# A change to a kernel

A Trainium2 kernel in raw Bass. Each change is traced through the code before it is run; then its result is given, and at the end why.

## The inputs

From the reference program:

~~~python
kernel_name = 'mk_gnn_preln_d4_gnn_r8_54a30b'
~~~

The reference program's inputs, by name, type and shape:

~~~text
x: float32 [6250, 128]
src: int32 [200000]
dst: int32 [200000]
edge_attr_32: float32 [200000, 32]
edge_attr_50: float32 [200000, 50]
edge_weight: float32 [200000]
node_vec1: float32 [6250, 1]
L0_gnn_W1: float32 [128, 128]
L0_gnn_W2: float32 [128, 128]
L0_gnn_w_ih: float32 [384, 256]
L0_gnn_w_hh: float32 [384, 128]
L0_gnn_b_ih: float32 [384]
L0_gnn_b_hh: float32 [384]
L1_gnn_W1: float32 [128, 128]
L1_gnn_b1: float32 [128]
L1_gnn_g1: float32 [128]
L1_gnn_bt1: float32 [128]
L1_gnn_W2: float32 [128, 128]
L1_gnn_b2: float32 [128]
L1_gnn_g2: float32 [128]
L1_gnn_bt2: float32 [128]
L2_gnn_We1: float32 [288, 256]
L2_gnn_be1: float32 [256]
L2_gnn_We2: float32 [256, 128]
L2_gnn_be2: float32 [128]
L2_gnn_g_msg: float32 [128]
L2_gnn_b_msg: float32 [128]
L2_gnn_Wn1: float32 [256, 256]
L2_gnn_bn1: float32 [256]
L2_gnn_Wn2: float32 [256, 128]
L2_gnn_bn2: float32 [128]
L2_gnn_g_node: float32 [128]
L2_gnn_b_node: float32 [128]
L3_gnn_mlp_w1: float32 [128, 50]
L3_gnn_mlp_b1: float32 [128]
L3_gnn_mlp_w2: float32 [128, 128]
L3_gnn_mlp_b2: float32 [128]
L3_gnn_lin1_w: float32 [128, 128]
L3_gnn_lin2_w: float32 [128, 128]
L3_gnn_lin2_b: float32 [128]
~~~

## The kernel

This version passes the check below. Parts that the changes do not touch are left out, as marked.

~~~python
from contextlib import ExitStack
import numpy as np
import concourse.bass as bass
from concourse import mybir
F32 = mybir.dt.float32
I32 = mybir.dt.int32
BF16 = mybir.dt.bfloat16
ALU = mybir.AluOpType
ACT = mybir.ActivationFunctionType
AX_X = mybir.AxisListType.X
P = 128
N = 6250
# ... lines 13 to 15 left out
BUCKETS = -(-N // P)
# ... lines 17 to 37 left out
GRP = 2
HALF = P // GRP
GROUPS = BUCKETS * P // GRP
KEYS = BUCKETS * GRP
NBATCH = -(-(ET + GROUPS - 1) // HALF)
CELLS = NBATCH * HALF
LG = CELLS // P
LP = 4
RING = 6
CP = 8
CB = HALF // CP
NOH = 4
NOH0 = 2
CQ = CP // 2
HALVES = HALF // CQ
TG = 3
# ... lines 54 to 64 left out
TGS = -(-BUCKETS // TG)
# ... lines 66 to 70 left out
def over_quads(eng, *steps):
    def turn(i, b):
        for step, lag in steps:
            at = i + (b - lag) // NB
            if not isinstance(at, int) or 0 <= at < NI:
# ... lines 76 to 85 left out
        self.sem, self.names = sem, names.split()
# ... lines 87 to 92 left out
def build(nc, a, out_x):
    es = ExitStack()
    def sb(name, shape, dt=F32, ctx=None):
        return (ctx or es).enter_context(nc.sbuf_tensor(name, shape, dt))
# ... lines 97 to 99 left out
    def sem(name):
        stage_sems.append(nc.alloc_semaphore(name))
        return stage_sems[-1]
# ... lines 103 to 121 left out
    adj_save = dram("adj_save", (NBATCH, P, HALF * KEYS), BF16)
    with es:
# ... lines 124 to 126 left out
        iota = numbers[:, 0:P]
# ... lines 128 to 153 left out
        def stage_lists(key_tab, lo_tab, w_tab, rel_tab, dst_tab, first_row):
            NL = 2 * TK + RK
            columns = (range(0, TK), range(TK, 2 * TK), range(2 * TK, NL))
            with ExitStack() as ctx:
# ... lines 158 to 185 left out
                slots = sb("l_slots", [LG, 2, GRP, HALF], F32, ctx)
                rels = sb("l_rels", [LG, 2, GRP, HALF], F32, ctx)
# ... lines 188 to 194 left out
                loaded, x_in, consts, vec = sem("l_loaded"), sem("l_x_in"), sem("l_consts"), sem("l_vec")
# ... lines 196 to 209 left out
                with nc.Block() as block:
# ... lines 211 to 240 left out
                    def _(g):
                        g.iota(numbers[:, :], [[1, GRP * P]], 0, 0, allow_small_or_imprecise_dtypes=True).then_inc(consts, 1)
                        for at in columns:
                            g.iota(tno[:, at.start:at.stop], [[P, len(at)]], 0, 1, allow_small_or_imprecise_dtypes=True).then_inc(consts, 1)
                        g.iota(number[:, :], [[1, P]], 0, P, allow_small_or_imprecise_dtypes=True).then_inc(consts, 1)
                        g.memset(ident[:, :], 0.0).then_inc(consts, 1)
                        g.memset(earlier[:, :], 1.0).then_inc(consts, 1)
                        g.wait_ge(consts, 7)
                        g.affine_select(out=ident[:, :], in_=ident[:, :], compare_op=ALU.not_equal, fill=1.0, base=0,
                                        pattern=[[-1, P]], channel_multiplier=1).then_inc(consts, 1)
                        g.affine_select(out=earlier[:, :], in_=earlier[:, :], compare_op=ALU.is_gt, fill=0.0, base=0,
                                        pattern=[[1, LG]], channel_multiplier=-1).then_inc(consts, 1)
                        g.memset(one[:, :], 1.0).then_inc(consts, 1)
                        g.wait_ge(tiles_known, 1)
                        for k, (which, g0, m) in enumerate(groups):
                            if k >= RING:
                                g.wait_ge(turned, before[k - RING + 1])
                            if which == 2:
                                at = 2 * LG + g0
                                g.indirect_dma_start(ends[:, k % RING, :, :, :].rearrange("p j k e -> p (j k e)"), None,
                                                     a["edge_ends"].rearrange("(r q) w -> r (q w)", q=RQ),
                                                     bass.IndirectOffsetOnAxis(ap=tix_i[:, at:at + 1], axis=0)).then_inc(ends_in[k % RING], 16)
                                continue
                            for j in range(m):
                                at = which * LG + g0 + j
                                g.indirect_dma_start(ends[:, k % RING, j, :, :].rearrange("p k e -> p (k e)"), None, a["edge_ends"],
                                                     bass.IndirectOffsetOnAxis(ap=tix_i[:, at:at + 1], axis=0)).then_inc(ends_in[k % RING], 16)
# ... lines 268 to 270 left out
                    def _(v):
# ... lines 272 to 284 left out
                        v.wait_ge(consts, 10)
# ... lines 286 to 293 left out
                        for k, (oh, w) in enumerate(((ohg, LG), (ohr, P))):
                            v.tensor_tensor(oh[:, :, :], part[:, k, :].unsqueeze(2).to_broadcast([P, NL, w]),
                                            numbers[:, 0:w].unsqueeze(1).to_broadcast([P, NL, w]), ALU.is_equal).then_inc(oh_made, 1)
# ... lines 297 to 345 left out
                        for k, (which, g0, m) in enumerate(groups):
# ... lines 347 to 368 left out
                            v.tensor_scalar(here[:, 0, 0:m, :], rel[:, 0:m, :], 0.0, None, ALU.is_equal)
                            then(v.tensor_scalar(here[:, 1, 0:m, :], rel[:, 0:m, :], 1.0, None, ALU.is_equal))
# ... lines 371 to 376 left out
                    def _(pe):
# ... lines 378 to 382 left out
                        pe.wait_ge(consts, 10)
# ... lines 384 to 405 left out
                    def _(s):
                        s.wait_ge(small_turned, 1)
                        s.copy(rel_tab[:, :, :].rearrange("p k g -> p (k g)"), ps_small[:, 0:2 * LG])
                        s.copy(dst_tab[:, :, :].rearrange("p k g -> p (k g)"), ps_small[:, 2 * LG:4 * LG])
# ... lines 410 to 414 left out
                        for k, (which, g0, m) in enumerate(groups):
                            for j in range(m):
# ... lines 417 to 419 left out
                                if which == 1:
                                    s.copy(edge_tab[:, :, cols], pt[at % 4][:, 0:3 * P].rearrange("p (k t) -> p k t", k=3)).then_inc(taken, 1)
                                    continue
                                if which == 2:
# ... lines 424 to 426 left out
                                    s.copy(run_tab[:, 0, here_n, j], pt[at % 4][:, 0:P])
                                    s.copy(run_tab[:, 1:3, here_n, j].bitcast(F32), pt[at % 4][:, P:3 * P].rearrange("p (k t) -> p k t", k=2)).then_inc(taken, 1)
                                    continue
                                s.copy(key_tab[:, cols], pt[at % 4][:, 0:P])
                                s.copy(lo_tab[:, cols], pt[at % 4][:, P:2 * P])
                                s.copy(w_tab[:, cols], pt[at % 4][:, 2 * P:3 * P]).then_inc(taken, 1)
        def buckets_of(eng, n):
            word = eng.value_load(bucket_row[0:1, bass.ds(n, 1)], min_val=0, max_val=(1 << 28) - 1)
# ... lines 435 to 469 left out
        def first_bucket(eng, row, n):
            return eng.value_load(row[0:1, bass.ds(n, 1)], min_val=0, max_val=NT - GRP)
        def place_hot(v, oh, rel_tab, g, k):
            return v.tensor_scalar(oh[:, k, :], numbers[:, :], rel_tab[:, k, bass.ds(g, 1)], None, ALU.is_equal)
        def rev_in_x():
            return x.rearrange("p t d -> p (t d)")[:, 0:(NT - 1) * (D + 1)].rearrange("p (t d) -> p t d", t=NT - 1)
        def run_bucket(eng, n, e):
            word = eng.value_load(run_row[0:1, bass.ds(RPB // 2 * n + e // 2, 1)], min_val=0, max_val=(1 << 14) - 1)
            return nc.s_assert_within(eng.snap((word >> (7 * (e % 2))) & 127), 0, BUCKETS - 1,
                                      skip_runtime_bounds_check_because="buckets are held to this range when the words are made")
        def stage_gru_sums(fwd, key_tab, lo_tab, w_tab, dst_tab):
            with ExitStack() as ctx:
                A = sb("g_A", [P, 2, KEYS, HALF], F32, ctx)
                AT = sb("g_AT", [P, 2, TG * P], F32, ctx)
                koh = sb("g_koh", [P, 2, 2, KEYS, CQ], BF16, ctx)
                kw = sb("g_kw", [P, NOH0, CP, KEYS], F32, ctx)
                loh = sb("g_loh", [P, NOH0, CP, P], F32, ctx)
                number = sb("g_number", [P, KEYS, CQ], BF16, ctx)
                hrow = sb("g_hrow", [P, 2, D + 1], F32, ctx)
                runs = sb("g_runs", [P, 2, 3, RD], I32, ctx)
                G = sb("g_G", [P, GR, RQ, D + 1], F32, ctx)
                Gw = sb("g_Gw", [P, 2, RQ, D + 2], F32, ctx)
                roh = sb("g_roh", [P, 2, RQ, P], F32, ctx)
                rev = rev_in_x()
                ps_cell = [ps(f"g_ps_cell{k}", ctx) for k in range(2)]
                ps_turn = [ps(f"g_ps_turn{k}", ctx) for k in range(2)]
                ps_rev = [ps(f"g_ps_rev{k}", ctx) for k in range(2)]
                ps_run = [ps(f"g_ps_run{k}", ctx) for k in range(2)]
                consts, koh_made, oh_ready, built, evacd = (sem(f"g_{k}") for k in ("consts", "koh_made", "oh_ready", "built", "evacd"))
                turned, at_ready, rev_made, rev_added, applied = (sem(f"g_{k}") for k in ("turned", "at_ready", "rev_made", "rev_added", "applied"))
                away, weighted, run_made, added = (sem(f"g_{k}") for k in ("away", "weighted", "run_made", "added"))
                gathered = [sem(f"g_gathered{b}") for b in range(2)]
                runs_in = [sem(f"g_runs_in{b}") for b in range(2)]
                rows_in = [sem(f"g_rows_in{b}") for b in range(GR)]
                def known(n):
                    return not isinstance(n, int) or 0 <= n < NBATCH
                def reversed_at(s):
                    return [(-2, TGS - 2), (-2, TGS - 1)] if s == 0 else [(-1, s - 1)]
                def tiles_of(k):
                    return range(TG * k, min(TG * (k + 1), BUCKETS))
                def over_bodies(eng, body):
                    over_batches(eng, body, peeled=2)
                    for bb in range(2):
                        body(NBATCH // 2, bb)
                with nc.Block() as block:
                    @block.sync
                    def _(sp):
                        def load(i, bb):
                            n = 2 * i + bb
                            if not (isinstance(n, int) and n < 2):
                                sp.wait_ge(weighted, RPB * (n - 1))
                            sp.dma_start(runs[:, bb, :, :], run_save[:, :, bass.ds(n * RD, RD)]).then_inc(runs_in[bb], 16)
                        over_batches(sp, load)
                    @block.gpsimd
                    def _(g):
                        g.iota(number[:, :, :], [[1, KEYS], [0, CQ]], 1, 0, allow_small_or_imprecise_dtypes=True).then_inc(consts, 1)
                        g.memset(hrow[:, :, D:D + 1], 1.0).then_inc(consts, 1)
                        g.memset(G[:, :, :, D:D + 1], 1.0).then_inc(consts, 1)
                        g.memset(Gw[:, :, :, D + 1:D + 2], 1.0).then_inc(consts, 1)
                        for n in range(NBATCH):
                            g.wait_ge(runs_in[n % 2], 16 * (n // 2 + 1))
                            for e in range(RPB):
                                m = RPB * n + e
                                if m >= GR:
                                    g.wait_ge(weighted, m - GR + 1)
                                for q in range(RQ):
                                    g.indirect_dma_start(G[:, e % GR, q, 0:D], None, table,
                                                         bass.IndirectOffsetOnAxis(ap=runs[:, n % 2, 0, RQ * e + q:RQ * e + q + 1], axis=0)
                                                         ).then_inc(rows_in[e % GR], 16)
                                if e == RPB - GR:
                                    if n >= 2:
                                        g.wait_ge(rev_made, TGS * (n - 1))
                                    g.indirect_dma_start(hrow[:, n % 2, 0:D], None, table,
                                                         bass.IndirectOffsetOnAxis(ap=dst_tab[:, n % 2, n // 2:n // 2 + 1], axis=0)
                                                         ).then_inc(gathered[n % 2], 16)
                        for b in range(2):
                            g.wait_ge(gathered[b], 16 * (NBATCH // 2))
                    @block.vector
                    def _(v):
                        v.memset(rev[:, :, :], 0.0).then_inc(rev_added, 2)
                        v.memset(fwd[:, :, :], 0.0).then_inc(added, 1)
                        v.wait_ge(rev_added, 2)
                        v.wait_ge(added, 1)
                        v.wait_ge(consts, 4)
                        def add_rev(n, s):
                            for back, k in reversed_at(s):
                                m = n + back
                                if not known(m):
                                    continue
                                at = tiles_of(k)
                                v.wait_ge(rev_made, TGS * m + k + 1)
                                if not (isinstance(m, int) and m == 0):
                                    v.wait_ge(rev_added, TGS * (m - 1) + k + 3)
                                v.tensor_tensor(rev[:, at.start:at.stop, :], rev[:, at.start:at.stop, :],
                                                ps_rev[(back + n_parity[0] + k) % 2][:, 0:len(at) * (D + 1)].rearrange("p (t d) -> p t d", t=len(at)),
                                                ALU.add).then_inc(rev_added, 1)
                        n_parity = [0]
                        def add_run(n, s):
                            if s not in ADD_AT:
                                return
                            back, e = ADD_AT[s]
                            if not known(n + back):
                                return
                            m = RPB * (n + back) + e
                            at = bass.ds(run_bucket(v, n + back, e), 1)
                            v.wait_ge(run_made, m + 1)
                            v.wait_ge(added, m + 1)
                            v.tensor_tensor(fwd[:, at, :], fwd[:, at, :], ps_run[e % 2][:, 0:D + 2].rearrange("p (o d) -> p o d", o=1),
                                            ALU.add).then_inc(added, 1)
                        def one_hots(c, b):
                            v.wait_ge(built, 2 * c + 2)
                            cells = bass.ds(c * CP, CP)
# ... lines 582 to 594 stand in the diff
                                n_then, s = (n, 2 * cc - 4) if cc >= 2 else (n - 1, 2 * cc + HALVES - 4)
                                n_parity[0] = bb if cc >= 2 else 1 - bb
                                add_rev(n_then, s)
                                add_run(n_then, s)
                                if known(n):
                                    one_hots(CB * n + cc, cc)
                                add_rev(n_then, s + 1)
                                add_run(n_then, s + 1)
                        over_bodies(v, body)
                    @block.scalar
                    def _(s):
                        s.wait_ge(consts, 4)
                        def make_run_oh(i, n, bb, e):
                            m = RPB * n + e
                            if e == 0:
                                s.wait_ge(runs_in[bb], 16 * (i + 1))
                            if not (isinstance(m, int) and m < 2):
                                s.wait_ge(run_made, m - 1)
                            for q in range(RQ):
                                last = s.activation(roh[:, e % 2, q, :], iota, ACT.Abs, bias=runs[:, bb, 1, RQ * e + q:RQ * e + q + 1].bitcast(F32), scale=-1.0)
                            last.then_inc(away, 1)
                            s.wait_ge(away, m + 1)
                            s.activation(roh[:, e % 2, :, :], roh[:, e % 2, :, :], ACT.Relu, bias=1.0, scale=-1.0)
                        def weigh_run(n, bb, e):
# ... lines 619 to 623 left out
                        def body(i, bb):
                            n = 2 * i + bb
                            for q in range(HALVES):
                                if known(n):
                                    s.wait_ge(built, HALVES * n + q + 1 + 2 * NOH0)
                                    if q == 0 and known(n - 2):
                                        s.wait_ge(applied, n - 1)
                                    s.copy(A[:, bb, :, q * CQ:(q + 1) * CQ], ps_cell[q % 2][:, 0:CQ * KEYS].rearrange("p (c k) -> p k c", k=KEYS)).then_inc(evacd, 1)
                                m = n - 1
                                if known(m):
                                    for k in (q,) if q < HALVES - 1 else (q, q + 1):
                                        g = TGS * m + k
                                        w = len(tiles_of(k)) * P
                                        b = (1 - bb + k) % 2
                                        s.wait_ge(turned, g + 1)
                                        if not (isinstance(g, int) and g < 2):
                                            s.wait_ge(rev_made, g - 1)
                                        s.copy(AT[:, b, 0:w], ps_turn[b][:, 0:w]).then_inc(at_ready, 1)
                                if known(n):
                                    if q in OH_AT:
                                        make_run_oh(i, n, bb, OH_AT[q])
                                    if q in SCALE_AT:
                                        weigh_run(n, bb, SCALE_AT[q])
                        over_bodies(s, body)
                    @block.tensor
                    def _(pe):
                        pe.sem_inc(built, 2 * NOH0)
                        pe.sem_inc(evacd, 2)
                        pe.sem_inc(at_ready, 2)
                        def make_cells(n, q):
                            g = HALVES * n + q
                            if q % 2 == 0:
                                pe.wait_ge(oh_ready, CB * n + q // 2 + 1)
                            pe.wait_ge(evacd, g + 1)
                            for r in range(CQ):
                                b, cell = q // 2 % NOH0, q % 2 * CQ + r
                                last = pe.matmul(ps_cell[q % 2][:, r * KEYS:(r + 1) * KEYS], loh[:, b, cell, :], kw[:, b, cell, :], start=True, stop=True)
# ... lines 661 to 671 left out
                        def turn(m, b, k):
# ... lines 673 to 676 left out
                            for t, hi in enumerate(tiles_of(k)):
                                last = pe.transpose(ps_turn[(b + k) % 2][:, t * P:(t + 1) * P],
                                                    A[:, b, GRP * hi:GRP * (hi + 1), :].rearrange("p j c -> p (j c)"), ident[:, :])
                            last.then_inc(turned, 1)
                        def sum_run(n, e):
                            m = RPB * n + e
                            pe.wait_ge(weighted, m + 1)
                            if not (isinstance(m, int) and m < 2):
# ... lines 685 to 688 left out
                        def body(i, bb):
                            n = 2 * i + bb
                            for q in range(HALVES):
                                if known(n):
                                    make_cells(n, q)
                                for back, k in reversed_at(q):
                                    if known(n + back):
                                        backward(n + back, (bb + back) % 2, i - 1 if back == -2 or bb == 0 else i, k)
                                if known(n - 1):
# ... lines 698 to 701 left out
                                if known(n) and q in RUN_AT:
                                    sum_run(n, RUN_AT[q])
                        over_bodies(pe, body)
        def chunk(c):
            return bass.ds(c * CT, CT)
        def spread(ap):
            return ap.unsqueeze(2).to_broadcast([P, CT, D])
        def across(ap):
            return ap.unsqueeze(1).to_broadcast([P, CT, D])
# ... lines 711 to 715 left out
        def stage_gru_nodes(fwd):
            with ExitStack() as ctx:
# ... lines 718 to 733 left out
                ps_turn = [ps(f"u_ps_turn{k}", ctx) for k in range(3)]
# ... lines 735 to 750 left out
                with nc.Block() as block:
# ... lines 752 to 764 left out
                    def _(pe):
                        def turn(c):
# ... lines 767 to 770 left out
                            for k in range(3):
                                for t in range(count(c)):
                                    rows = nodes[:, c % 2, k, t, :] if k < 2 else hin[:, CT * c + t, :]
                                    last = pe.transpose(ps_turn[k][:, t * P:(t + 1) * P], rows, ident[:, :])
# ... lines 775 to 813 left out
                    def _(v):
                        def means(c):
                            if c >= 2:
                                v.wait_ge(turned, c - 1)
                            for k, rows in enumerate((fwd, rev)):
                                v.tensor_tensor(nodes[:, c % 2, k, 0:count(c), :], rows[:, tiles_in(c), 0:D],
                                                inv[:, k, tiles_in(c)].unsqueeze(2).to_broadcast([P, count(c), D]), ALU.mult).then_inc(means_ready, 1)
# ... lines 821 to 889 left out
                    def _(s):
                        def take(c):
# ... lines 892 to 895 left out
                            for k in range(3):
                                last = s.copy(fm[:, c % 2, k, 0:cols(c)], ps_turn[k][:, 0:cols(c)])
# ... lines 898 to 915 left out
        def stage_cf_table(h):
            with ExitStack() as ctx:
# ... lines 918 to 920 left out
                ps_turn = [ps(f"t3_ps_turn{k}", ctx) for k in range(2)]
# ... lines 922 to 928 left out
                with nc.Block() as block:
# ... lines 930 to 938 left out
                    def _(pe):
                        def turn(c):
                            if c >= 2:
                                pe.wait_ge(fm_ready, c - 1)
                            for t in range(count(c)):
                                last = pe.transpose(ps_turn[c % 2][:, t * P:(t + 1) * P], h[:, QT * c + t, 0:D], ident[:, :])
# ... lines 945 to 957 left out
                    def _(s):
                        for c in range(NQ):
# ... lines 960 to 962 left out
                            s.copy(fm[:, c % 2, 0:cols(c)], ps_turn[c % 2][:, 0:cols(c)]).then_inc(fm_ready, 1)
# ... lines 964 to 970 left out
        def stage_gcn_rows(name, acc, parts, w_name, dis, h=None, y=None, bn=None):
            with ExitStack() as ctx:
# ... lines 973 to 976 left out
                ps_turn = [ps(f"{name}_ps_turn{k}", ctx) for k in range(2)]
# ... lines 978 to 985 left out
                with nc.Block() as block:
# ... lines 987 to 991 left out
                    def _(pe):
                        pe.wait_ge(loaded, 16)
                        def turn(c):
                            if c >= 2:
                                pe.wait_ge(fm_ready, c - 1)
                            for t in range(CT):
                                last = pe.transpose(ps_turn[c % 2][:, t * P:(t + 1) * P], h[:, c * CT + t, 0:D], ident[:, :])
# ... lines 999 to 1030 left out
                    def _(s):
                        for n in range(NCH + 3):
                            if n < NCH:
                                if n >= 2:
                                    s.wait_ge(product, n - 1)
                                if h is not None:
                                    s.wait_ge(turned, n + 1)
                                    s.copy(fm[:, n % 2, :], ps_turn[n % 2][:, :]).then_inc(fm_ready, 1)
# ... lines 1039 to 1041 left out
                            if 0 <= c < NCH:
                                s.wait_ge(scaled, c + 1)
                                s.copy(parts[:, at(c), 0, :], acc[:, at(c), :]).then_inc(part1, 1)
                            c = n - 2
                            if 0 <= c < NCH:
                                s.wait_ge(rest1, c + 1)
                                s.copy(parts[:, at(c), 1, :], rest[:, c % 2, 0:many(c), :]).then_inc(part2, 1)
                            c = n - 3
                            if c >= 0:
                                s.wait_ge(rest2, c + 1)
                                s.copy(parts[:, at(c), 2, :], last_rest[:, c % 2, 0:many(c), :])
        def stage_adj_sums(name, acc, parts, rel_tab, first_row, key_tab, lo_tab):
            with ExitStack() as ctx:
                A = sb(f"{name}_A", [P, 2, KEYS, HALF], BF16, ctx)
                koh = sb(f"{name}_koh", [P, NOH, 2, KEYS, CP // 2], BF16, ctx)
                loh = sb(f"{name}_loh", [P, NOH, 2, P, CP // 2], BF16, ctx)
                number = sb(f"{name}_number", [P, P, CP // 2], BF16, ctx)
# ... lines 1059 to 1063 left out
                numbered, oh_ready, built = sem(f"{name}_numbered"), sem(f"{name}_oh_ready"), sem(f"{name}_built")
# ... lines 1065 to 1067 left out
                with nc.Block() as block:
                    @block.gpsimd
                    def _(g):
                        g.iota(number[:, :, :], [[1, P], [0, CP // 2]], 0, 0, allow_small_or_imprecise_dtypes=True).then_inc(numbered, 1)
                    @block.sync
                    def _(sp):
                        def store(i, bb):
                            sp.wait_ge(evacd, CB * (2 * i + bb + 1) + 2)
                            sp.dma_start(adj_save[bass.ds(2 * i + bb, 1)].rearrange("o p k -> p (o k)"),
# ... lines 1077 to 1081 left out
                    def _(v):
# ... lines 1083 to 1088 left out
                        def add_up(i, bb):
                            n = 2 * i + bb
                            at = bass.ds(first_bucket(v, first_row, n), GRP)
# ... lines 1092 to 1095 left out
                        def one_hots(i, bb):
                            n = 2 * i + bb
                            for cc in range(CB):
                                c = CB * n + cc
                                b = cc % NOH
                                v.wait_ge(built, c + 1)
                                for tab, oh, k0, many in ((lo_tab, loh, 0, P), (key_tab, koh, 1, KEYS)):
                                    last = v.tensor_tensor(
                                        oh[:, b, :, :, :],
                                        tab[:, bass.ds(c * CP, CP)].rearrange("p (u r) -> p u r", u=2).unsqueeze(2).to_broadcast([P, 2, many, CP // 2]),
                                        number[:, k0:k0 + many, :].unsqueeze(1).to_broadcast([P, 2, many, CP // 2]), ALU.is_equal)
                                last.then_inc(oh_ready, 1)
                                if cc == 2 and not (isinstance(n, int) and n < 3):
                                    add_up(i - 1 - (1 - bb), 1 - bb)
                                if cc == 3 and not (isinstance(n, int) and n < 2):
                                    reduce(i - 1, bb)
                        v.sem_inc(added, 1)
                        over_batches(v, one_hots, peeled=2)
# ... lines 1114 to 1118 left out
                    def _(s):
                        def take_cells(i, bb):
                            n = 2 * i + bb
                            for cc in range(CB):
                                c = CB * n + cc
                                s.wait_ge(built, c + 1 + NOH)
                                if cc == 0 and not (isinstance(n, int) and n < 2):
                                    s.wait_ge(applied, n - 1)
                                    s.wait_ge(stored[bb], 16 * i)
                                for u in range(2):
                                    c0 = cc * CP + u * (CP // 2)
                                    last = s.copy(A[:, bb, :, c0:c0 + CP // 2],
                                                  ps_cell[cc % 2][u][:, 0:CP // 2 * KEYS].rearrange("p (c k) -> p k c", k=KEYS))
# ... lines 1132 to 1134 left out
                    def _(pe):
# ... lines 1136 to 1150 left out
                        def cells(i, bb):
                            n = 2 * i + bb
                            for cc in range(CB):
                                c = CB * n + cc
                                pe.wait_ge(oh_ready, c + 1)
                                pe.wait_ge(evacd, c + 1)
                                for u in range(2):
                                    for r in range(CP // 2):
                                        last = pe.matmul(ps_cell[cc % 2][u][:, r * KEYS:(r + 1) * KEYS], loh[:, cc % NOH, u, :, r],
                                                         koh[:, cc % NOH, u, :, r], start=True, stop=True)
                                last.then_inc(built, 1)
                                if cc and not (isinstance(n, int) and n == 0):
                                    if cc == 1:
                                        pe.wait_ge(evacd, CB * n + 2)
                                        pe.wait_ge(reduced, n)
                                    apply(1 - bb, range(7 * (cc - 1), 7 * cc))
                                if cc == 5 and not (isinstance(n, int) and n < 2):
                                    place(n - 2, bb)
                        def last_one():
                            pe.wait_ge(evacd, CB * NBATCH + 2)
# ... lines 1171 to 1174 left out
                        over_batches(pe, cells, last_one)
        def stage_adj_again(name, acc, parts, rel_tab, first_row):
            AB = 4
            with ExitStack() as ctx:
                A = sb(f"{name}_A", [P, AB, KEYS, HALF], BF16, ctx)
# ... lines 1180 to 1186 left out
                with nc.Block() as block:
# ... lines 1188 to 1194 left out
                    def _(v):
                        def add_up(n):
                            at = bass.ds(first_bucket(v, first_row, n), GRP)
# ... lines 1198 to 1232 left out
        def stage_gcn_norm(name, acc, dis, y, bn, par_name):
            with ExitStack() as ctx:
# ... lines 1235 to 1239 left out
                ps_turn = ps(f"{name}_ps_turn", ctx)
# ... lines 1241 to 1244 left out
                with nc.Block() as block:
# ... lines 1246 to 1249 left out
                    def _(pe):
                        T.start(pe)
                        with pe.Fori(0, NCH) as c:
                            pe.wait_ge(*V.now("cur", c))
                            pe.wait_ge(*S.before("y", c))
                            for t in range(CT):
                                last = pe.transpose(ps_turn[:, t * P:(t + 1) * P], cur[:, t, :], ident[:, :])
# ... lines 1257 to 1277 left out
                    def _(s):
                        S.start(s)
                        s.wait_ge(loaded, 16)
                        with s.Fori(0, NCH) as c:
                            s.wait_ge(*T.now("turned", c))
                            s.activation(y[:, bass.ds(c * CH, CH)], ps_turn[:, :], ACT.Identity, bias=par[:, 0:1]).then_inc(S.sem, 1)
# ... lines 1284 to 1321 left out
        def stage_dis(dis):
            root, known = sem("root"), sem("known")
            with nc.Block() as block:
                @block.scalar
                def _(s):
                    s.wait_ge(known, 1)
                    s.activation(dis[:, :], dis[:, :], ACT.Sqrt).then_inc(root, 1)
                @block.vector
                def _(v):
                    v.tensor_scalar(dis[:, :], deg[:, :, 1], 1.0, None, ALU.add).then_inc(known, 1)
                    v.wait_ge(root, 1)
                    v.reciprocal(dis[:, :], dis[:, :])
        def stage_mp_tables(h, own):
            with ExitStack() as ctx:
# ... lines 1336 to 1339 left out
                ps_turn = [ps(f"m_ps_turn{k}", ctx) for k in range(2)]
# ... lines 1341 to 1348 left out
                with nc.Block() as block:
                    @block.sync
                    def _(sp):
                        loader(sp, loaded, [(w[:, :, :], a["l2_we1n"]), (be1[:, :], a["l2_be1"].to_broadcast([P, 2 * D]))])
                        sp.dma_start(own[BN:P, :, :], a["l2_we1e"].unsqueeze(1).to_broadcast([DE2, NBK, 2 * D])).then_inc(saved, 16)
# ... lines 1354 to 1364 left out
                    def _(pe):
                        def turn(c):
                            if c >= 2:
                                pe.wait_ge(fm_ready, c - 1)
                            for t in range(QT):
                                last = pe.transpose(ps_turn[c % 2][:, t * P:(t + 1) * P], h[:, QT * c + t, :], ident[:, :])
# ... lines 1371 to 1390 left out
                    def _(v):
                        v.wait_ge(loaded, 32)
                        for c in range(NQ):
                            v.wait_ge(dst_made, c + 1)
                            for k in range(len(buckets_in(c)) // 2):
                                last = v.tensor_tensor(own[0:BN, QB * c + 2 * k:QB * c + 2 * k + 2, :],
                                                       ps_dst[c % 2 * 2 + k][0:BN, :].rearrange("p (t d) -> p t d", t=2),
                                                       be1[0:BN, :].unsqueeze(1).to_broadcast([BN, 2, 2 * D]), ALU.add)
                            last.then_inc(own_ready, 1)
                    @block.scalar
                    def _(s):
                        def take_turned(c):
# ... lines 1403 to 1406 left out
                            s.copy(fm[:, c % 2, :], ps_turn[c % 2][:, 0:QN]).then_inc(fm_ready, 1)
                        take_turned(0)
                        for c in range(NQ):
# ... lines 1410 to 1414 left out
                            s.copy(rows[:, c % 2, 0:2, :].rearrange("p t d -> p (t d)"), ps_src[0][:, :])
                            s.copy(rows[:, c % 2, 2, :], ps_src[1][:, 0:2 * D]).then_inc(rows_ready, 1)
        def stage_mp_edges(edge_tab, own, hid):
            with ExitStack() as ctx:
# ... lines 1419 to 1424 left out
                ps_turn = [ps(f"p_ps_turn{k}", ctx) for k in range(2)]
                ps_pre = [ps(f"p_ps_pre{k}", ctx) for k in range(4)]
                ps_sum = [ps(f"p_ps_sum{k}", ctx) for k in range(2)]
                rel_ready, gidx_ready, away, oh_ready = (sem(f"p_{k}") for k in ("rel_ready", "gidx_ready", "away", "oh_ready"))
# ... lines 1429 to 1433 left out
                with nc.Block() as block:
                    @block.sync
                    def _(sp):
                        def load(i, b):
                            n = NB * i + b
                            at = [sp.value_load(tile_row[0:1, bass.ds(i * U + H * b + q, 1)], min_val=0, max_val=(ET - 1) * P) for q in range(H)]
                            sp.wait_ge(product, n + 1)
                            sp.nop(nofuse=True)
                            for q in range(H):
                                sp.dma_start(lhs[BN:P, b, q, :], a["edge32"][:, bass.ds(at[q], P)]).then_inc(edges_in[b], 16)
                        over_quads(sp, (load, 0))
                    @block.gpsimd
                    def _(g):
                        def gather(i, b):
                            g.wait_ge(gidx_ready, NB * i + b + 1)
                            g.nop(nofuse=True)
                            for q in range(H):
                                g.indirect_dma_start(G[:, H * b + q, :], None, table2,
                                                     bass.IndirectOffsetOnAxis(ap=gidx[:, b, q:q + 1], axis=0)).then_inc(gathered[b], 16)
                        over_quads(g, (gather, 0))
                    @block.vector
                    def _(v):
# ... lines 1456 to 1464 left out
                        def add_up(i, b):
                            n = NB * i + b
                            bucket = buckets_of(v, n)
                            for q in range(H):
                                at = bass.ds(bucket[q], 1)
# ... lines 1470 to 1476 left out
                    def _(s):
                        def one_hot(i, b):
                            n = NB * i + b
                            s.wait_ge(summed, 2 * n + 2)
                            s.copy(gidx[:, b, :], edge_tab[:, 0, bass.ds(i * U + H * b, H)]).then_inc(gidx_ready, 1)
                            s.copy(rel[:, b, :], edge_tab[:, 1, bass.ds(i * U + H * b, H)]).then_inc(rel_ready, 1)
                            s.wait_ge(rel_ready, n + 1)
                            for q in range(H):
                                last = s.activation(oh[:, b, q, :], iota[:, 0:BN], ACT.Abs, bias=rel[:, b, q:q + 1], scale=-1.0)
                            last.then_inc(away, 1)
                            s.wait_ge(away, n + 1)
                            s.activation(oh[:, b, :, :], oh[:, b, :, :], ACT.Relu, bias=1.0, scale=-1.0).then_inc(oh_ready, 1)
                        def take_ohT(i, b):
# ... lines 1490 to 1492 left out
                            s.copy(lhs[0:BN, b, :, :].rearrange("p q e -> p (q e)"), ps_turn[b % 2][0:BN, :]).then_inc(ohT_ready, 1)
# ... lines 1494 to 1501 left out
                    def _(pe):
                        pe.sem_inc(summed, 2 * NB)
                        pe.sem_inc(product, NB)
                        def turn_oh(i, b):
                            n = NB * i + b
                            pe.wait_ge(oh_ready, n + 1)
                            pe.wait_ge(ohT_ready, n + 1)
                            for q in range(H):
                                last = pe.transpose(ps_turn[b % 2][0:BN, q * P:(q + 1) * P], oh[:, b, q, :], ident[:, :])
                            last.then_inc(turned, 1)
                        def products(i, b):
# ... lines 1513 to 1517 left out
                            for q in range(H):
                                last = pe.matmul(ps_pre[b % 2 * 2 + q // 2][:, q % 2 * 2 * D:(q % 2 + 1) * 2 * D], lhs[:, b, q, :],
                                                 own[:, bass.ds(bucket[q], 1), :].rearrange("p o d -> p (o d)"), start=True, stop=True)
# ... lines 1521 to 1531 left out
        def stage_mp_nodes(hid):
            with ExitStack() as ctx:
# ... lines 1534 to 1573 left out
                def rows_of(c, ap):
                    return ap.unsqueeze(1).to_broadcast([P, count(c), D])
                def per_node(c, ap):
                    return ap[:, tiles_in(c)].unsqueeze(2).to_broadcast([P, count(c), D])
                def flat(c, ap):
                    return ap[:, tiles_in(c), :].rearrange("p t d -> p (t d)")
                with nc.Block() as block:
                    @block.sync
                    def _(sp):
                        loader(sp, loaded, [
                            (we2[:, :, :], a["l2_we2"]), (be2[:, :], a["l2_be2"].to_broadcast([P, D])), (wn1[:, :, :], a["l2_wn1"]),
                            (bn1[:, :], a["l2_bn1"]), (wn2[:, :, :], a["l2_wn2"]),
                            (rowp[:, :, :], a["l2_rows"].unsqueeze(0).to_broadcast([P, 5, D])), (mask[:, :], a["mask"])])
# ... lines 1587 to 1752 left out
                    def _(s):
                        def take_hidT(c):
# ... lines 1755 to 1757 left out
                            for k in range(2):
                                last = s.copy(hidT[:, c % 2, k, 0:cols(c)], ps_a[c % 2][k][:, 0:cols(c)])
# ... lines 1760 to 1768 left out
                        def take_aggT(c):
# ... lines 1770 to 1772 left out
                            s.copy(aggT[:, c % 2, 0:cols(c)], ps_t[c % 2][:, 0:cols(c)]).then_inc(aggT_ready, 1)
# ... lines 1774 to 1826 left out
        def stage_cf_edges(edge_tab, acc, fac):
            with ExitStack() as ctx:
# ... lines 1829 to 1846 left out
                cur_ready, gidx_ready, oh_ready = sem("c_cur_ready"), sem("c_gidx_ready"), sem("c_oh_ready")
# ... lines 1848 to 1853 left out
                with nc.Block() as block:
                    @block.sync
                    def _(sp):
# ... lines 1857 to 1859 left out
                        def load(i, b):
                            n = NB * i + b
                            at = [sp.value_load(tile_row[0:1, bass.ds(i * U + H * b + q, 1)], min_val=0, max_val=(ET - 1) * P) for q in range(H)]
                            sp.wait_ge(linear, n + 1)
                            sp.nop(nofuse=True)
                            for q in range(H):
                                sp.dma_start(ed[0:DE3, b, q * P:(q + 1) * P], a["edge50"][:, bass.ds(at[q], P)]).then_inc(edges_in[b], 16)
                        over_quads(sp, (load, 0))
                    @block.gpsimd
                    def _(g):
# ... lines 1870 to 1874 left out
                        def gather(i, b):
                            g.wait_ge(gidx_ready, NB * i + b + 1)
                            g.nop(nofuse=True)
                            for q in range(H):
                                g.indirect_dma_start(G[:, H * b + q, :], None, table,
                                                     bass.IndirectOffsetOnAxis(ap=gidx[:, b, q:q + 1], axis=0)).then_inc(gathered[b], 16)
                        over_quads(g, (gather, 0))
                    @block.vector
                    def _(v):
# ... lines 1884 to 1894 left out
                        def one_hot(i, b):
                            n = NB * i + b
                            v.wait_ge(cur_ready, n + 1)
                            for q in range(H):
                                last = v.tensor_scalar(oh[:, b, q, :], iota[:, 0:BN], cur[:, b, q, 0:1], cur[:, b, q, 1:2], ALU.is_equal, ALU.mult)
                            last.then_inc(oh_ready, 1)
# ... lines 1901 to 1905 left out
                        def add_up(i, b):
# ... lines 1907 to 1909 left out
                            for q in range(H):
                                at = bass.ds(bucket[q], 1)
# ... lines 1912 to 1917 left out
                    def _(s):
                        s.wait_ge(loaded, 64)
                        s.preload_act_table_set("natural_log_exp_and_others")
                        def fetch(i, b):
                            n = NB * i + b
                            s.wait_ge(summed, n + 1)
                            s.copy(gidx[:, b, :], edge_tab[:, 0, bass.ds(i * U + H * b, H)]).then_inc(gidx_ready, 1)
                            s.copy(cur[:, b, :, 1], fac[:, bass.ds(i * U + H * b, H)])
                            s.copy(cur[:, b, :, 0], edge_tab[:, 1, bass.ds(i * U + H * b, H)]).then_inc(cur_ready, 1)
                        def softplus(i, b):
# ... lines 1928 to 1930 left out
                            if not (isinstance(n, int) and n < 2):
# ... lines 1932 to 1940 left out
                    def _(pe):
# ... lines 1942 to 1947 left out
                        def line(i, b):
                            n = NB * i + b
                            pe.wait_ge(edges_in[b], 16 * H * (i + 1))
                            if not (isinstance(n, int) and n < 2):
# ... lines 1952 to 1971 left out
        def stage_cf_nodes(acc):
            with ExitStack() as ctx:
# ... lines 1974 to 1979 left out
                ps_turn = [ps(f"f_ps_turn{k}", ctx) for k in range(2)]
# ... lines 1981 to 1990 left out
                with nc.Block() as block:
# ... lines 1992 to 2009 left out
                    def _(pe):
                        def turn(c):
                            if c >= 2:
                                pe.wait_ge(fm_ready, c - 1)
                            for j, bucket in enumerate(range(QB * c, min(QB * (c + 1), NBK))):
                                last = pe.transpose(ps_turn[c % 2][:, j * BN:(j + 1) * BN], acc[0:BN, bucket, :], ident[0:BN, 0:BN])
# ... lines 2016 to 2045 left out
                    def _(s):
                        def take_turned(c):
# ... lines 2048 to 2050 left out
                            s.copy(fm[:, c % 2, 0:cols(c)], ps_turn[c % 2][:, 0:cols(c)]).then_inc(fm_ready, 1)
# ... lines 2052 to 2060 left out
                            s.activation(p, u, ACT.Relu).then_inc(act_step, 1)
                            s.activation(m, u, ACT.Abs).then_inc(act_step, 1)
                            s.wait_ge(act_step, 4 * c + 2)
                            s.activation(m, m, ACT.Exp, scale=-1.0).then_inc(act_step, 1)
                            s.wait_ge(act_step, 4 * c + 3)
                            s.activation(m, m, ACT.Ln, bias=1.0).then_inc(act_step, 1)
        graph = es.enter_context(ExitStack())
        key_tab = sb("key_tab", [P, CELLS], BF16, graph)
        lo_tab = sb("lo_tab", [P, CELLS], BF16, graph)
        rel_tab = sb("rel_tab", [P, 2, LG], F32, graph)
        first_row = sb("first_row", [1, NBATCH], I32, graph)
        with ExitStack() as l0:
            dst_tab = sb("dst_tab", [P, 2, LG], I32, l0)
            w_tab = sb("w_tab", [P, CELLS], F32, l0)
            stage_lists(key_tab, lo_tab, w_tab, rel_tab, dst_tab, first_row)
            stage_done()
            fwd = sb("fwd", [P, NT, D + 2], F32, l0)
            stage_gru_sums(fwd, key_tab, lo_tab, w_tab, dst_tab)
            stage_done()
            stage_gru_nodes(fwd)
            stage_done()
        with ExitStack() as l1:
            dis = sb("dis", [P, NT], F32, l1)
            bn = sb("bn", [P, 2], F32, l1)
            stage_dis(dis)
            stage_done()
            acc = sb("acc", [P, NT, D], F32, l1)
            with ExitStack() as first:
# ... lines 2089 to 2095 left out
                stage_adj_sums("a1", acc, parts, rel_tab, first_row, key_tab, lo_tab)
# ... lines 2097 to 2142 left out
def laid_out(inputs):
# ... lines 2144 to 2148 left out
    r = {"x": nm(f["x"]), "mask": nm(f["node_vec1"])[:, :, 0].copy()}
# ... lines 2150 to 2200 left out
~~~

## The check

Each version is built for the chip and then run in the instruction-level simulator with its race detector on. The run must end, and the outputs must be finite and agree with the reference within bounds. A version can fail by a data race, a semaphore race, a deadlock, NaN or inf, wrong values, a read of memory that it has not written, or a refusal by the build. The simulator fills memory that was never written with NaN and refuses most reads of bytes that still belong to an earlier tile. The race detector takes semaphore waits and drains, with what follows from them, as order. Queue order serves between TensorE's matmuls and transposes, except in the row-tile case below; on another engine it does not order a compute instruction's write after an earlier compute instruction's read, whatever the distance. It also counts as data races, when nothing orders them, two engines on one PSUM bank and 32-partition quadrant, reads included; two matmuls from different row tiles of one tiling mode into one bank and quadrant; and two Pool instructions in which different Q7 cores both read or both write the same 16 partitions, the cores being counted from each operand's start partition. A wait on an engine's compute instruction covers its earlier compute instructions. Most reads of SBUF or PSUM bytes last written under another tensor's name are refused, padding included.

## Change 1, to the kernel above

~~~diff
--- before.py
+++ after.py
@@ -582,13 +582,16 @@
                             v.tensor_tensor(koh[:, b % 2, :, :, :],
                                             key_tab[:, cells].rearrange("p (u r) -> p u r", u=2).unsqueeze(2).to_broadcast([P, 2, KEYS, CQ]),
                                             number[:, :, :].unsqueeze(1).to_broadcast([P, 2, KEYS, CQ]), ALU.is_equal).then_inc(koh_made, 1)
-                            v.tensor_tensor(loh[:, b % NOH0, :, :], lo_tab[:, cells].unsqueeze(2).to_broadcast([P, CP, P]),
-                                            iota.unsqueeze(1).to_broadcast([P, CP, P]), ALU.is_equal)
+                            for u in range(2):
+                                half = bass.ds(c * CP + u * CQ, CQ)
+                                v.tensor_tensor(loh[:, b % NOH0, u * CQ:(u + 1) * CQ, :], lo_tab[:, half].unsqueeze(2).to_broadcast([P, CQ, P]),
+                                                iota.unsqueeze(1).to_broadcast([P, CQ, P]), ALU.is_equal)
                             v.wait_ge(koh_made, c + 1)
-                            v.tensor_tensor(kw[:, b % NOH0, :, :].rearrange("p (u r) k -> p u r k", u=2),
-                                            koh[:, b % 2, :, :, :].rearrange("p u k r -> p u r k"),
-                                            w_tab[:, cells].rearrange("p (u r) -> p u r", u=2).unsqueeze(3).to_broadcast([P, 2, CQ, KEYS]),
-                                            ALU.mult).then_inc(oh_ready, 1)
+                            for u in range(2):
+                                half = bass.ds(c * CP + u * CQ, CQ)
+                                last = v.tensor_tensor(kw[:, b % NOH0, u * CQ:(u + 1) * CQ, :], koh[:, b % 2, u, :, :].rearrange("p k r -> p r k"),
+                                                       w_tab[:, half].unsqueeze(2).to_broadcast([P, CQ, KEYS]), ALU.mult)
+                            last.then_inc(oh_ready, 1)
                         def body(i, bb):
                             n = 2 * i + bb
                             for cc in range(CB):
~~~

### Trace

1. The diff, hunk by hunk.
 - The single `loh` write over `[P, CP, P]` becomes two writes, `u = 0, 1`, each covering `u * CQ:(u + 1) * CQ` of slot `b % NOH0`. They read `lo_tab[:, half]` and `iota`, with no increment.
 - `v.wait_ge(koh_made, c + 1)` keeps its place between the `loh` and `kw` work.
 - The single `kw` write over `[P, 2, CQ, KEYS]` becomes two writes of `[P, CQ, KEYS]`, reading `koh[:, b % 2, u, :, :]` and `w_tab[:, half]`. `oh_ready` moves to `last`, the second of them.
 - No PSUM bank, buffer size, semaphore or tag is new. `cells` is still used by the untouched `koh` instruction.

2. Constants: P = 128, HALF = 64, CP = 8, CB = 64 // 8 = 8, CQ = 4, HALVES = 16, NOH0 = 2, BUCKETS = 49, KEYS = 98. CQ * 2 = 8 = CP, so two halves cover a chunk with no remainder.

3. Do the `loh` halves write the same values? For c = 0, u = 0 the source is `bass.ds(0, 4)` and the destination rows are 0:4. For u = 1 the source is `bass.ds(4, 4)` and the rows are 4:8. For c = 5 the sources are 40..43 and 44..47, the destination slot 5 % 2 = 1, rows 0:4 and 4:8. The old write put column `c * 8 + j` in row j, and the new pair does the same. The last chunk has c * 8 = CELLS - 8, so u = 1 reads CELLS - 4 to CELLS - 1, the same final column as before. All 8 rows are written before `oh_ready`.

4. Does `kw` keep its layout? The old destination was split as `p (u r) k -> p u r k`, so row u * 4 + r, key k received `koh[u, k, r] * w_tab[c * 8 + u * 4 + r]`. The new destination is rows u * 4 to u * 4 + 3. The source `koh[:, b % 2, u, :, :]` has shape [P, 98, 4]; `"p k r -> p r k"` makes it [P, 4, 98]. The weight is [P, 4], unsqueezed at 2 and broadcast to [P, 4, 98]. The output shape is [P, 4, 98]. All three agree, and row r of half u gets the same product. The tensor engine reads `kw[:, b, cell, :]` with `cell = q % 2 * CQ + r`: for q = 1, r = 2 this is row 6, which came from u = 1, r = 2. The values are unchanged.

5. Are the operands legal? Every operand is in SBUF and starts at partition 0, so the quadrant rule for two SBUF inputs has nothing to meet. The bf16 `lo_tab` start moves by 4 elements (8 bytes) and the F32 `w_tab` start by 16 bytes, both multiples of the element size. Later dims step within a partition. The new patterns have fewer or equally many dims than the removed ones, and broadcast inputs with a zero step were already present. The output dtype is still F32 for both tensors.

6. Is `koh` complete before both `kw` halves read it? The Trainium skill's page on VectorE warns that a same-engine read after write is not made safe by the drain. The `koh` instruction increments `koh_made` once per chunk. For c = 0 the wait is for 1; for c = 9 it is for 10. Both new `kw` instructions stand after this wait, and each reads only half u of what that one instruction wrote. The wait closes the read for both.

7. Can the tensor engine read a half that is not done? `make_cells` at even q waits `oh_ready >= CB * n + q // 2 + 1`. At n = 0, q = 0 that is 1; at n = 1, q = 6 it is 12, chunk 11. The increment sits on the second `kw` write, which follows the first `kw` write and both `loh` writes on one engine. A wait on an engine's compute instruction covers its earlier compute instructions, so all four are covered. At odd q there is no wait, but the even q before it on the same queue already took the full chunk. The total remains one increment per chunk; had each half incremented, the count would have run ahead, but only `last` carries it.

8. Does a new write overtake an old read of `loh` or `kw`? At chunk c the vector engine waits `built >= 2 * c + 2`. `built` begins at 2 * NOH0 = 4 and gains one per q. At c = 0 and c = 1 the waits are 2 and 4, met by the preset, and slots 0 and 1 are fresh. At c = 2 the wait is 6, so q = 0 and q = 1 are finished, which are the readers of chunk 0 in slot 0. At c = 17 the wait is 36, meaning 32 halves, chunks 0..15; chunk 15 was the last reader of slot 1. This wait precedes all four split writes. The increments of `built` themselves lie in omitted lines 661 to 671, but they are untouched and the count matches the scalar wait `HALVES * n + q + 1 + 2 * NOH0`.

9. Does the next `koh` write overtake a `kw` read? This is the delicate one, because queue order does not order a write after a read on the vector engine. Chunk c writes `koh` slot `b % 2`, last read by chunk c - 2, now by two instructions. Its `built` wait implies that the tensor engine finished chunk c - 2, which in turn waited for `oh_ready` c - 1, raised by the second `kw` read of chunk c - 2. The first `kw` read is earlier on that engine and so covered too. For c = 2 the chain is built 6, then q = 1, then oh_ready 1. It holds for both halves.

10. Do the two halves collide with each other? `loh` rows 0:4 and 4:8 are disjoint, as are `kw` rows 0:4 and 4:8. Neither half reads what the other writes.

11. Can the run stall? No wait was added and no threshold changed. `oh_ready` still reaches c + 1 after chunk c. The loop's two extra dynamic starts per chunk, `c * CP + 4` for `lo_tab` and `w_tab`, are the same kind of expression as `c * CP`. `last` is assigned inside `one_hots` before use, and no other function shares it. Neighbours `add_rev` and `add_run` touch `rev`, `fwd`, `run_row` and PSUM only, with their own semaphores.

12. Weighing: no fault has been found. The riskiest new access is the first `kw` instruction, which reads `koh` without an increment of its own. Its read is closed by `v.wait_ge(koh_made, c + 1)` before it, and its reuse by `v.wait_ge(built, 2 * c + 2)` through `last.then_inc(oh_ready, 1)`. What remains is a small risk in how the builder handles the extra dynamic offsets. The forecast is a pass.

Verdict before the run: it passes the check (chance of passing: 95 in 100).

### Result

The version passed the check. It also gave the right result on a Trainium2 chip.

## Why change 1 passed

A near version failed with a data race:

~~~text
PsumBankConflict: PSUM bank conflict (core 0): Activation WRITE(g_ps_turn1) and the earlier DVE READ(g_ps_turn1) both use PSUM bank 3, partitions 0-31, and nothing orders them: the earlier instruction is DVE instruction #283 and engine Activation is only synchronized with DVE instructions through #279.
Prior Instruction I-7530 : DVE TensorTensor wait:S[g_koh_made]>=5 out=[dt.float32@g_kw_set:[[1568, 128], [1, 784]]] in=[dt.bfloat16@g_koh_set:[[1568, 128], [392, 2], [1, 4], [4, 98]], dt.float32@g_ps_turn1_set+416:[[512, 128], [1, 8], [0, 98]]] op=AluOpType.mult  update:S[g_oh_ready]++1
[cut]
~~~

From that version to this one (the hunks that bear on the fault; 5 others are left out):

~~~diff
--- before.py
+++ after.py
@@ -499,7 +499,4 @@
                 turned, at_ready, rev_made, rev_added, applied = (sem(f"g_{k}") for k in ("turned", "at_ready", "rev_made", "rev_added", "applied"))
                 away, weighted, run_made, added = (sem(f"g_{k}") for k in ("away", "weighted", "run_made", "added"))
-                numbers_made, w_made = sem("g_numbers_made"), sem("g_w_made")
-                lows = ps_turn[0][:, TG * P:(TG + 1) * P]
-                weights = [ps_turn[1][:, TG * P + b * HALF:TG * P + (b + 1) * HALF] for b in range(2)]
                 gathered = [sem(f"g_gathered{b}") for b in range(2)]
                 runs_in = [sem(f"g_runs_in{b}") for b in range(2)]
@@ -588,11 +583,14 @@
                                             key_tab[:, cells].rearrange("p (u r) -> p u r", u=2).unsqueeze(2).to_broadcast([P, 2, KEYS, CQ]),
                                             number[:, :, :].unsqueeze(1).to_broadcast([P, 2, KEYS, CQ]), ALU.is_equal).then_inc(koh_made, 1)
-                            v.tensor_tensor(loh[:, b % NOH0, :, :], lo_tab[:, cells].unsqueeze(2).to_broadcast([P, CP, P]),
-                                            lows.unsqueeze(1).to_broadcast([P, CP, P]), ALU.is_equal)
+                            for u in range(2):
+                                half = bass.ds(c * CP + u * CQ, CQ)
+                                v.tensor_tensor(loh[:, b % NOH0, u * CQ:(u + 1) * CQ, :], lo_tab[:, half].unsqueeze(2).to_broadcast([P, CQ, P]),
+                                                iota.unsqueeze(1).to_broadcast([P, CQ, P]), ALU.is_equal)
                             v.wait_ge(koh_made, c + 1)
-                            v.tensor_tensor(kw[:, b % NOH0, :, :].rearrange("p (u r) k -> p u r k", u=2),
-                                            koh[:, b % 2, :, :, :].rearrange("p u k r -> p u r k"),
-                                            weights[parity][:, b * CP:(b + 1) * CP].rearrange("p (u r) -> p u r", u=2).unsqueeze(3).to_broadcast([P, 2, CQ, KEYS]),
-                                            ALU.mult).then_inc(oh_ready, 1)
+                            for u in range(2):
+                                half = bass.ds(c * CP + u * CQ, CQ)
+                                last = v.tensor_tensor(kw[:, b % NOH0, u * CQ:(u + 1) * CQ, :], koh[:, b % 2, u, :, :].rearrange("p k r -> p r k"),
+                                                       w_tab[:, half].unsqueeze(2).to_broadcast([P, CQ, KEYS]), ALU.mult)
+                            last.then_inc(oh_ready, 1)
                         def body(i, bb):
                             n = 2 * i + bb
@@ -611,11 +607,5 @@
                     @block.scalar
                     def _(s):
-                        s.wait_ge(consts, 5)
-                        s.copy(lows, iota).then_inc(numbers_made, 1)
-                        s.copy(weights[0], w_tab[:, 0:HALF]).then_inc(w_made, 1)
-                        def next_weights(n, bb):
-                            if not (isinstance(n, int) and n == 0):
-                                s.wait_ge(oh_ready, CB * n)
-                            s.copy(weights[1 - bb], w_tab[:, bass.ds((n + 1) * HALF, HALF)]).then_inc(w_made, 1)
+                        s.wait_ge(consts, 4)
                         def make_run_oh(i, n, bb, e):
                             m = RPB * n + e
@@ -654,6 +644,4 @@
                                         s.copy(AT[:, b, 0:w], ps_turn[b][:, 0:w]).then_inc(at_ready, 1)
                                 if known(n):
-                                    if q == 7 and known(n + 1):
-                                        next_weights(n, bb)
                                     if q in OH_AT:
                                         make_run_oh(i, n, bb, OH_AT[q])
~~~

The halves of `kw` could most easily have broken on `koh`, written just before them on VectorE. `v.wait_ge(koh_made, c + 1)` precedes both reads. `last.then_inc(oh_ready, 1)` publishes all four split writes, and `v.wait_ge(built, 2 * c + 2)` guards reuse of the slots. The weights come from `w_tab` in SBUF, so no PSUM bank enters this instruction.

The near version shows what that source prevents. Its `kw` multiply read `weights[parity]`, inside `ps_turn[1]`. Offset 416 is 384 + 32, so parity 0 and b = 4; `g_koh_made >= 5` agrees with c = 4. The ScalarE writer is not named. It is likely `next_weights` at n = 0, q = 7, copying into `weights[1]` at 448 in the same bank. At n = 0 it skips the `oh_ready` wait. ScalarE had then waited for `built` >= 12, which is eight halves, chunks 0 to 3, so chunk 4's read was unordered.

The rule is in the message and in the Trainium skill's PSUM page: two engines on one bank and quadrant need order, even at different columns. The two halves of `weights` were disjoint columns only.

The trace in hindsight. The forecast was right. Steps 6, 7 and 9 decided it: `koh_made` orders the read, one `oh_ready` increment per chunk covers both halves, and the `built` chain (built 6, q = 1, oh_ready 1 at c = 2) frees the `koh` slot. Steps 3 and 4 recount correctly: columns 40 to 47 at c = 5, and row 6 for q = 1, r = 2. Step 8 rested on left-out lines for one `built` increment per q; the pass agrees with that count. The doubt in step 12 about the builder and the extra dynamic offsets is settled by the run.

To carry over. When an instruction is split into halves, check that the input wait precedes both, that the single increment sits on the last, and that the slot-reuse chain covers the first. When an operand is moved into a PSUM bank that another engine writes, check order by bank and quadrant, not by column.
